# A change to a kernel

A Trainium2 kernel in Tile. Each change is traced through the code before it is run; then its result is given, and at the end why.

## The inputs

From the reference program:

~~~python
kernel_name = 'mk_adaln_d2_jaxref_r8_4f40ed'
~~~

The reference program's inputs, by name, type and shape:

~~~text
L0_attn_x: float32 [16, 512, 128]
L0_attn_w_attn: float32 [128, 384]
L0_attn_w_proj: float32 [128, 128]
L0_ffn_W_r: float32 [128, 128]
L0_ffn_W_k: float32 [128, 128]
L0_ffn_W_v: float32 [128, 128]
L0_ffn_mu_r: float32 [128]
L0_ffn_mu_k: float32 [128]
L0_c: float32 [16, 128]
L0_wmod: float32 [128, 768]
L1_attn_Wq: float32 [128, 128]
L1_attn_Wk: float32 [128, 128]
L1_attn_Wv: float32 [128, 128]
L1_attn_Wg: float32 [128, 128]
L1_attn_Wo: float32 [128, 128]
L1_attn_gn_w: float32 [128]
L1_attn_gn_b: float32 [128]
L1_ffn_Wqkv: float32 [384, 128]
L1_ffn_bqkv: float32 [384]
L1_ffn_Wo: float32 [128, 128]
L1_ffn_bo: float32 [128]
L1_ffn_g1: float32 [128]
L1_ffn_be1: float32 [128]
L1_ffn_g2: float32 [128]
L1_ffn_be2: float32 [128]
L1_ffn_Wg: float32 [8, 128]
L1_ffn_W1: float32 [8, 128, 512]
L1_ffn_b1: float32 [8, 512]
L1_ffn_W2: float32 [8, 512, 128]
L1_ffn_b2: float32 [8, 128]
L1_c: float32 [16, 128]
L1_wmod: float32 [128, 768]
~~~

## The kernel

This version passes the check below. Parts that the changes do not touch are left out, as marked.

~~~python
import math
from contextlib import ExitStack
import numpy as np
import concourse.bass as bass
import concourse.tile as tile
from concourse import mybir
from concourse._compat import with_exitstack
from concourse.masks import make_identity
F32 = mybir.dt.float32
BF16 = mybir.dt.bfloat16
U32, I32 = mybir.dt.uint32, mybir.dt.int32
AF = mybir.ActivationFunctionType
ALU = mybir.AluOpType
AX = mybir.AxisListType
P = 128
B, T, C = 16, 512, 128
NH, HD = 16, 8
MH, MD = 4, 32
# ... lines 19 to 27 stand in the diff
DEN_EPS = 1e-6
NEG = -1e30
NSLOT = B * T // P + NE - 1
REGION = B * T
R_X, R_G, R_RES, R_END = np.cumsum([0, C, C, C]).tolist()
E_W1, E_W2, E_NB1, E_OUT, E_END = np.cumsum([0, DF, DF, NFC, 1]).tolist()
NONE = 1e6
V_MUR, V_MUK, V_GNW, V_GNB, V_BQ, V_BK, V_BV, V_BO, V_G1, V_BE1, V_G2, V_BE2 = range(12)
V_B2 = 12
V_B1 = V_B2 + NE
NVEC = V_B1 + NE * NFC
A_C0, A_WMOD0, A_ATTN, A_PROJ, A_R, A_K, A_V, A_END = np.cumsum(
    [0, B, 6 * C, 3 * C, C, C, C, C]
).tolist()
B_C1, B_WMOD1, B_Q, B_K, B_V, B_G, B_O, B_QKV, B_O2, B_GATE, B_END = np.cumsum(
# ... lines 43 to 59 stand in the diff
    c[:, K_MASK : K_MASK + P] = np.where(same, f32(0.0), f32(NEG))
    inv_freq = f32(1.0) / f32(10000.0) ** (np.arange(0, HD, 2, dtype=f32) / f32(HD))
    freqs = inv_freq[r % (HD // 2)][:, None] * np.arange(T, dtype=f32)[None, :]
    gamma = 1.0 - 2.0 ** (-5.0 - (r // HD).astype(np.float64))
    decay = gamma[:, None] ** (np.arange(T, dtype=np.float64) - T // 2)[None, :]
    for a, by in enumerate((decay * HD**-0.5, 1.0 / decay)):
        c[:, K_COS + a * T : K_COS + (a + 1) * T] = np.cos(freqs) * by
        c[:, K_SIN + a * T : K_SIN + (a + 1) * T] = np.sin(freqs) * by
    c[:, K_TRI : K_TRI + P] = r[:, None] < r[None, :]
    group = np.arange(4 * NBLK)
    c[:, K_TOK : K_TOK + 4 * NBLK] = (r // GRP * T + r % GRP)[:, None] + GRP * group[None, :]
    c[:, K_ROW] = r
    c[:, K_FILL : K_FILL + T * B // P] = P * np.arange(T * B // P)
    c[:, K_REG : K_REG + NE] = REGION * np.arange(NE)
    c[:, K_EXP : K_EXP + NE] = np.arange(NE)
    return c
def overlapped(chains, width=2):
    chains, running = iter(chains), []
    while True:
        while len(running) < width and (chain := next(chains, None)) is not None:
            running.append(chain)
        if not running:
            return
        for chain in list(running):
            if next(chain, chain) is chain:
                running.remove(chain)
@with_exitstack
def tile_adaln(ctx: ExitStack, tc: tile.TileContext, x, wa, wb, vec, wex, const, out):
    nc = tc.nc
    mm = nc.tensor.matmul
    tt, ts = nc.vector.tensor_tensor, nc.vector.tensor_scalar
    stt = nc.vector.scalar_tensor_tensor
    cp = ctx.enter_context(tc.tile_pool(name="const", bufs=1))
    big = ctx.enter_context(tc.tile_pool(name="big", bufs=1))
    dp = ctx.enter_context(tc.tile_pool(name="dram", bufs=1, space=bass.MemoryType.DRAM))
    token_rows = dp.tile([B * T, R_END], F32, name="token_rows")
    wa_sb = cp.tile([P, A_END], F32, name="wa_sb")
    vec_sb = cp.tile([P, NVEC], F32, name="vec_sb")
    con = cp.tile([P, K_END], F32, name="con")
    wb_sb = cp.tile([P, B_END], F32, name="wb_sb")
    nc.scalar.dma_start(out=wa_sb, in_=wa)
# ... lines 101 to 122 stand in the diff
        return sb[:, at : at + n]
    def v(i):
        return vec_sb[:, i : i + 1]
    def groups(t):
        return t.rearrange("p (g m) -> p g m", m=P)
# ... lines 128 to 134 stand in the diff
    nc.gpsimd.memset(lneps, LN_EPS)
    eps4 = cp.tile([P, NG], F32, name="eps4")
    nc.gpsimd.memset(eps4, LN_EPS)
    power = cp.tile([P, NG], F32, name="power")
    nc.gpsimd.memset(power, -0.5)
    avg = cp.tile([P, P], F32, name="avg")
# ... lines 141 to 165 stand in the diff
    half = HD // 2
    ts(wrot_v[:, :, 0:half], wqk[:, :, half:HD], -1.0, None, ALU.mult)
    nc.vector.tensor_copy(wrot_v[:, :, half:HD], wqk[:, :, 0:half])
    t_ps = bank()
    nc.tensor.transpose(t_ps[:, 0:C], wcol(wb_sb, B_V), ident)
    wvt = cp.tile([P, C], F32, name="wvt")
    nc.vector.tensor_copy(wvt, t_ps[:, 0:C])
    cen_h = cp.tile([P, P], F32, name="cen_h")
    ts(cen_h, blk, -1.0 / HD, None, ALU.mult)
# ... lines 175 to 182 stand in the diff
    wmix = cp.tile([P, 2, 2, C], F32, name="wmix")
    for a, at in enumerate((A_R, A_K)):
        ts(wmix[:, a, 0], wcol(wa_sb, at), mu[:, a : a + 1], None, ALU.mult)
        ts(wmix[:, a, 1], wcol(wa_sb, at), omu[:, a : a + 1], None, ALU.mult)
    def modulation(sb, at_c, at_w, name):
        ct = sb[:, at_c : at_c + B]
        sg = cp.tile([P, B], F32, name=name + "_sg")
        nc.scalar.activation(sg, ct, AF.Sigmoid)
        tt(sg, sg, ct, ALU.mult)
        ps = bank()
        for i in range(6):
            mm(
                ps[:, i * B : (i + 1) * B],
                lhsT=sb[:, at_w + i * C : at_w + (i + 1) * C],
                rhs=sg,
                start=True,
                stop=True,
            )
        m = cp.tile([P, 6, B], F32, name=name)
        nc.vector.tensor_copy(m.rearrange("p i b -> p (i b)"), ps[:, : 6 * B])
        for i in (1, 4):
            ts(m[:, i, :], m[:, i, :], 1.0, None, ALU.add)
        for i in (2, 5):
            g = m[:, i, :]
            sign = cp.tile([P, B], F32, name=f"{name}_s{i}")
            ts(sign, g, 0.0, 2.0, ALU.is_ge, ALU.mult)
            ts(sign, sign, -1.0, None, ALU.add)
            size = cp.tile([P, B], F32, name=f"{name}_a{i}")
            stt(size, g, -1.0, g, ALU.mult, ALU.max)
            stt(g, size, 0.25, sign, ALU.max, ALU.mult)
        return m
    mod0 = modulation(wa_sb, A_C0, A_WMOD0, "mod0")
# ... lines 215 to 221 stand in the diff
            nc.vector.bn_stats(st[:, g, :], X[:, b, g, :])
        for g in range(NG):
            nc.vector.bn_aggr(mv[:, g, :], st[:, g, :])
        yield
        rs = wk.tile([P, NG], F32, tag="rs", name="rs")
# ... lines 227 to 236 stand in the diff
                ALU.subtract,
# ... lines 238 to 251 stand in the diff
            mm(
                groups(ps)[:, n, :],
                lhsT=gate[:, b : b + 1].to_broadcast([P, P]),
                rhs=ident,
                start=True,
                stop=True,
            )
        yield
        w = wk.tile([P, 4, C], F32, tag="gated", name="gated")
        for n, (wn, factor) in enumerate(
            (
                (wcol(wa_sb, A_PROJ), 1.0),
                (wcol(wa_sb, A_V), 0.5),
                (wcol(wb_sb, B_O), 0.5),
            )
        ):
            stt(w[:, n], wn, factor, groups(ps)[:, n, :], ALU.mult, ALU.mult)
        nc.scalar.copy(w[:, 3], groups(ps)[:, 3, :])
        yield
        return w
    def by_token(ps, src, w):
        for g in range(NG):
            mm(
                groups(ps)[:, g, :],
                lhsT=groups(src)[:, g, :],
                rhs=w,
# ... lines 278 to 467 stand in the diff
        r_ps = bank()
        for g in range(NG):
            for late in range(2):
                mm(
                    groups(r_ps)[:, g, :],
                    lhsT=hs[:, 1 - late + g * P : 1 - late + (g + 1) * P],
                    rhs=wmix[:, 0, late],
                    start=late == 0,
                    stop=late == 1,
                )
        k_ps = bank()
        for late in range(2):
            mm(
                k_ps,
                lhsT=wmix[:, 1, late],
                rhs=hs[:, 1 - late : 1 - late + T],
                start=late == 0,
                stop=late == 1,
            )
# ... lines 487 to 493 stand in the diff
        vp = bank()
        by_token(vp, ka, w[:, 1])
        yield
        stt(th, th, 1.0, vp, ALU.add, ALU.mult)
        yield
        xb = X[:, b].rearrange("p g c -> p (g c)")
        nc.gpsimd.tensor_tensor(xb, xb, th, ALU.add)
        yield
# ... lines 502 to 518 stand in the diff
        gate = work("th")
        nc.scalar.activation(gate, g_ps, AF.Tanh, scale=0.5)
# ... lines 521 to 559 stand in the diff
        yield from linear_attention(b, w)
        yield from channel_mix(b, w)
        yield from retention(b, w)
        res = work("xn")
        nc.gpsimd.tensor_tensor(
# ... lines 565 to 583 stand in the diff
    nc.gpsimd.memset(none, NONE)
    nc.sync.dma_start(out=order.rearrange("(p n) a -> p (n a)", p=P), in_=none)
    by_group = token_rows.rearrange("(s g n) k -> s n g k", s=B, n=GRP)
    ex = ep.tile([P, NE, E_END], F32, name="ex")
    nc.sync.dma_start(out=ex[:, :, 0 : E_NB1], in_=wex)
    nc.vector.tensor_scalar(
        ex[:, :, E_NB1 : E_OUT],
        vec_sb[:, V_B1 : V_B1 + NE * NFC].rearrange("p (e f) -> p e f", f=NFC),
        -1.0,
        None,
        ALU.mult,
    )
    eo = bank()
    for e in range(NE):
        for f in range(NFC):
            mm(
                eo[:, e : e + 1],
                lhsT=ex[:, e, E_W2 + f * C : E_W2 + (f + 1) * C],
                rhs=v(V_B1 + e * NFC + f),
                start=f == 0,
                stop=f == NFC - 1,
            )
    nc.vector.tensor_tensor(
        ex[:, :, E_OUT], eo[:, 0:NE], vec_sb[:, V_B2 : V_B2 + NE], ALU.add
    )
    wg = ep.tile([P, NE], F32, name="wg")
    nc.vector.tensor_scalar(wg, wcol(wb_sb, B_GATE, NE), v(V_G1), None, ALU.mult)
    wg_ps = bank()
    mm(wg_ps[:, 0:NE], lhsT=cen, rhs=wg, start=True, stop=True)
    mm(
        wg_ps[:, NE : 2 * NE],
        lhsT=v(V_BE1).to_broadcast([P, P]),
        rhs=wcol(wb_sb, B_GATE, NE),
        start=True,
        stop=True,
    )
    wgc = ep.tile([P, 2, NE], F32, name="wgc")
    nc.vector.tensor_copy(wgc.rearrange("p a e -> p (a e)"), wg_ps[:, 0 : 2 * NE])
    gg2 = ep.tile([P, B, GRP], F32, name="gg2")
    ts(
        gg2,
        mod1[:, 5, :].unsqueeze(2).to_broadcast([P, B, GRP]),
        v(V_G2),
        None,
        ALU.mult,
    )
    gg2_ps = bank()
    nc.tensor.transpose(gg2_ps[:, 0:P], gg2.rearrange("p s n -> p (s n)"), ident)
    rows = []
    for n in range(2):
        row = ep.tile([P, 4, R_RES], F32, name=f"row{n}")
        nc.vector.tensor_copy(
            row[:, :, R_G:R_RES], gg2_ps[:, 0:C].unsqueeze(1).to_broadcast([P, 4, C])
        )
        rows.append(row)
    tri = ep.tile([P, P], BF16, name="tri")
    nc.vector.tensor_copy(tri, wcol(con, K_TRI))
# ... lines 641 to 643 left out
    nc.vector.tensor_copy(cnt[:, :, 0], wcol(con, K_REG, NE))
# ... lines 645 to 647 left out
    def attention(i):
        h = H[:, i, :]
        qk_ps = banks()
        for a in range(2):
            mm(qk_ps[:, a, :], lhsT=wcol(wb_sb, B_QKV + a * C), rhs=h, start=True, stop=True)
        yield
        qk = work2("qk")
        nc.scalar.activation(qk[:, 0, :], qk_ps[:, 0, :], AF.Identity, bias=v(V_BQ))
        nc.vector.tensor_scalar(qk[:, 1, :], qk_ps[:, 1, :], v(V_BK), None, ALU.add)
        yield
        v_ps = bank()
        for g in range(4):
            mm(
                v_ps[:, g * P : (g + 1) * P],
                lhsT=h[:, g * P : (g + 1) * P],
                rhs=wcol(wb_sb, B_QKV + 2 * C),
# ... lines 664 to 667 left out
        vt = work("o")
        nc.scalar.copy(vt, v_ps)
        yield
        ot_ps = bank()
        for hp in range(2):
            s_ps = banks()
            for g in range(4):
                for a in range(2):
                    r0 = (2 * hp + a) * MD
                    mm(
                        s_ps[:, a, g * P : (g + 1) * P],
                        lhsT=qk[r0 : r0 + MD, 0, g * P : (g + 1) * P],
                        rhs=qk[r0 : r0 + MD, 1, g * P : (g + 1) * P],
# ... lines 681 to 684 left out
            sc = wk.tile([P, 8, P], F32, tag="kv", name="sc")
            nc.vector.scalar_tensor_tensor(
                sc,
                s_ps.rearrange("p a (g m) -> p (a g) m", m=P),
                1.0 / math.sqrt(MD),
                mask.unsqueeze(1).to_broadcast([P, 8, P]),
                ALU.mult,
                ALU.add,
            )
            yield
            top = wk.tile([P, 8], F32, tag="top", name="top")
            nc.vector.tensor_reduce(top, sc, AX.X, ALU.max)
            yield
            pr = wk.tile([P, 8, P], F32, tag="st", name="pr")
            nc.gpsimd.tensor_tensor(
                pr, sc, top.unsqueeze(2).to_broadcast([P, 8, P]), ALU.subtract
            )
            yield
            nc.scalar.activation(pr, pr, AF.Exp)
            yield
            tot = wk.tile([P, 8], F32, tag="tot", name="tot")
            nc.vector.tensor_reduce(tot, pr, AX.X, ALU.add)
            nc.vector.reciprocal(tot, tot)
            yield
            att = wk.tile([P, 8, P], F32, tag="qs", name="att")
            nc.gpsimd.tensor_tensor(
                att, pr, tot.unsqueeze(2).to_broadcast([P, 8, P]), ALU.mult
            )
            yield
            at_ps = p2.tile([P, 8, P], F32, tag="banks", name="at_ps")
            for n in range(8):
                nc.tensor.transpose(at_ps[:, n, :], att[:, n, :], ident)
            yield
            attT = wk.tile([P, 8, P], F32, tag="ex", name="attT")
            nc.vector.tensor_copy(attT[:, 0:4, :], at_ps[:, 0:4, :])
            nc.scalar.copy(attT[:, 4:8, :], at_ps[:, 4:8, :])
            yield
            for a in range(2):
                r0 = (2 * hp + a) * MD
                for g in range(4):
                    mm(
                        ot_ps[r0 : r0 + MD, g * P : (g + 1) * P],
                        lhsT=vt[:, g * P + r0 : g * P + r0 + MD],
# ... lines 728 to 732 left out
        o = work("y")
        nc.scalar.activation(o, ot_ps, AF.Identity, bias=v(V_BV))
        yield
        pr_ps = bank()
        mm(pr_ps, lhsT=wcol(wb_sb, B_O2), rhs=o, start=True, stop=True)
        yield
        nc.vector.scalar_tensor_tensor(h, pr_ps, v(V_BO), h, ALU.add, ALU.add)
    def small(shape, tag, dtype=F32):
        return wk.tile(shape, dtype, tag=tag, name=tag)
    def stats(pool, src, n, tag):
        st = pool.tile([P, n, 6], F32, tag=tag + "_st", name="st", bufs=3)
        mv = pool.tile([P, n, 2], F32, tag=tag + "_mv", name="mv", bufs=3)
        for g in range(n):
            nc.vector.bn_stats(st[:, g, :], src[:, g * C : (g + 1) * C])
# ... lines 747 to 749 left out
        rs = pool.tile([P, n], F32, tag=tag + "_rs", name="rs", bufs=3)
        nc.scalar.activation(rs, mv[:, :, 1], AF.Sqrt, bias=lneps)
        yield
        nc.vector.reciprocal(rs, rs)
        return mv, rs
    def route(i):
        r = H[:, i, :]
        row = rows[i % 2]
        t_ps = bank()
        for g in range(4):
            nc.tensor.transpose(t_ps[:, g * P : (g + 1) * P], r[:, g * P : (g + 1) * P], ident)
        lg = bank()
        for g in range(4):
            mm(
# ... lines 764 to 770 left out
        mv, rs = yield from stats(wk, t_ps, 4, "route")
        for g in range(4):
            nc.vector.tensor_scalar(
                row[:, g, R_X:R_G],
                t_ps[:, g * C : (g + 1) * C],
# ... lines 776 to 784 left out
        nc.vector.tensor_tensor(
            eq,
            lg[:, 0 : 4 * NE].rearrange("p (g e) -> p g e", e=NE),
            rs.unsqueeze(2).to_broadcast([P, 4, NE]),
            ALU.mult,
        )
        nc.vector.tensor_tensor(
            eq, eq, wgc[:, 1, :].unsqueeze(1).to_broadcast([P, 4, NE]), ALU.add
        )
        top = small([P, 4], "top4")
        nc.vector.tensor_reduce(top, eq, AX.X, ALU.max)
        yield
        nc.vector.tensor_tensor(
            eq, eq, top.unsqueeze(2).to_broadcast([P, 4, NE]), ALU.is_equal
        )
        nc.vector.tensor_tensor(
            eq, eq, wcol(con, K_RANK, NE).unsqueeze(1).to_broadcast([P, 4, NE]), ALU.mult
        )
        first = small([P, 4], "first")
        nc.vector.tensor_reduce(first, eq, AX.X, ALU.max)
        yield
        nc.vector.tensor_tensor(
            eq, eq, first.unsqueeze(2).to_broadcast([P, 4, NE]), ALU.is_equal
# ... lines 808 to 811 left out
        pos_ps = bank()
        hot_f = hot.rearrange("p g e -> p (g e)")
        mm(pos_ps[:, 0 : 4 * NE], lhsT=tri, rhs=hot_f, start=True, stop=True)
        mm(pos_ps[:, 4 * NE : 8 * NE], lhsT=ones, rhs=hot_f, start=True, stop=True)
# ... lines 816 to 820 left out
        nc.vector.tensor_tensor_scan(
# ... lines 822 to 826 left out
            ALU.add,
# ... lines 828 to 831 left out
        nc.vector.tensor_tensor(
# ... lines 833 to 835 left out
            ALU.add,
# ... lines 837 to 839 left out
        nc.vector.tensor_reduce(to, pos, AX.X, ALU.add)
# ... lines 841 to 843 left out
        for g in range(4):
            nc.gpsimd.indirect_dma_start(
                out=order,
                out_offset=bass.IndirectOffsetOnAxis(ap=idx[:, g : g + 1], axis=0),
                in_=con[:, K_TOK + 4 * i + g : K_TOK + 4 * i + g + 1],
                in_offset=None,
            )
    def attend_and_route(i):
        yield from attention(i)
        yield
        yield from route(i)
    overlapped(attend_and_route(i) for i in range(NBLK))
    psum.close()
    tp = ctx.enter_context(tc.tile_pool(name="tiles", bufs=1))
    sp = ctx.enter_context(tc.tile_pool(name="ps", bufs=2, space=bass.MemoryType.PSUM))
# ... lines 859 to 861 left out
    tt(count, cnt[:, :, 0], wcol(con, K_REG, NE), ALU.subtract)
    nfill = T * B // P
    fill = table([P, NE, nfill], "fill")
    tt(
        fill,
        count.unsqueeze(2).to_broadcast([P, NE, nfill]),
        wcol(con, K_FILL, nfill).unsqueeze(1).to_broadcast([P, NE, nfill]),
# ... lines 869 to 871 left out
    nc.vector.tensor_reduce(tiles, fill, AX.X, ALU.add)
# ... lines 873 to 875 left out
    nc.vector.tensor_tensor_scan(upto, one8, tiles, 0.0, ALU.mult, ALU.add)
    start = table([P, NE], "start")
    tt(start, upto, tiles, ALU.subtract)
    slot_n = con[:, K_ROW : K_ROW + 1]
    ind = table([P, NE], "ind")
    ts(ind, start, slot_n, None, ALU.is_le)
    tmp = table([P, NE], "tmp")
    ts(tmp, upto, slot_n, None, ALU.is_gt)
    tt(ind, ind, tmp, ALU.mult)
    of_slot = table([P, 3], "of_slot")
    tt(tmp, ind, wcol(con, K_EXP, NE), ALU.mult)
    nc.vector.tensor_reduce(of_slot[:, 0:1], tmp, AX.X, ALU.add)
    base = table([P, NE], "base")
    nc.vector.scalar_tensor_tensor(
        base, wcol(con, K_REG, NE), 1.0 / P, start, ALU.mult, ALU.subtract
    )
    ts(base, base, slot_n, None, ALU.add)
    tt(tmp, ind, base, ALU.mult)
    nc.vector.tensor_reduce(of_slot[:, 1:2], tmp, AX.X, ALU.add)
    nc.vector.tensor_reduce(of_slot[:, 2:3], ind, AX.X, ALU.add)
# ... lines 896 to 898 left out
    nc.gpsimd.indirect_dma_start(
# ... lines 900 to 902 left out
        in_offset=bass.IndirectOffsetOnAxis(ap=line[0:NSLOT], axis=0),
    )
    unused = table([P, 1], "unused")
    ts(unused, of_slot[:, 2:3], -NONE, NONE, ALU.mult, ALU.add)
    ts(listed[0:NSLOT], listed[0:NSLOT], unused[0:NSLOT], None, ALU.max)
    list_ps = sp.tile([P, P], F32, tag="x_ps", name="list_ps")
    nc.tensor.transpose(list_ps[:, 0:NSLOT], listed[0:NSLOT], ident[0:NSLOT, 0:NSLOT])
# ... lines 910 to 912 left out
    ts(take, list_ps[:, 0:NSLOT], float(B * T - 1), None, ALU.min)
    e_ps = sp.tile([P, P], F32, tag="a_ps", name="e_ps")
    nc.tensor.transpose(e_ps[0:1, :], of_slot[:, 0:1], ident)
# ... lines 916 to 918 left out
    def expert_tile(s):
        x_in = tp.tile([P, R_END], F32, tag="x_in", name="x_in", bufs=4)
        nc.gpsimd.indirect_dma_start(
# ... lines 922 to 924 left out
            in_offset=bass.IndirectOffsetOnAxis(ap=take[:, s : s + 1], axis=0),
        )
        e = nc.scalar.value_load(expert_i[0:1, s : s + 1], min_val=0, max_val=NE - 1)
        w = tp.tile([P, E_END], F32, tag="w", name="w", bufs=3)
        nc.scalar.copy(w, ex[:, bass.ds(e, 1), :].rearrange("p a k -> p (a k)"))
        yield
        x_ps = sp.tile([P, P], F32, tag="x_ps", name="x_ps")
        nc.tensor.transpose(x_ps, x_in[:, R_X:R_G], ident)
        yield
        y = tp.tile([P, P], F32, tag="y", name="y", bufs=3)
        nc.scalar.activation(y, x_ps, AF.Identity, bias=v(V_BE1), scale=v(V_G1))
        yield
        h_ps = sp.tile([P, NFC, P], F32, tag="h_ps", name="h_ps")
        for f in range(NFC):
            mm(
# ... lines 940 to 946 left out
        hid = tp.tile([P, NFC, P], F32, tag="hid", name="hid", bufs=3)
        tt(hid, h_ps, w[:, E_NB1:E_OUT].unsqueeze(2).to_broadcast([P, NFC, P]), ALU.max)
        yield
        o_ps = sp.tile([P, P], F32, tag="o_ps", name="o_ps")
        for f in range(NFC):
            mm(
                o_ps,
                lhsT=w[:, E_W2 + f * C : E_W2 + (f + 1) * C],
# ... lines 955 to 959 left out
        acc = tp.tile([P, P], F32, tag="acc", name="acc", bufs=3)
        nc.vector.scalar_tensor_tensor(acc, o_ps, w[:, E_OUT:E_END], y, ALU.add, ALU.add)
# ... lines 962 to 980 left out
    overlapped((expert_tile(s) for s in range(NSLOT)), width=4)
def kernel(**inputs):
# ... lines 983 to 986 left out
        return np.ascontiguousarray(np.concatenate(columns, axis=1))
# ... lines 988 to 1045 left out
    args = [
        nc.dram_tensor(
# ... lines 1048 to 1051 left out
    args.append(nc.dram_tensor("out_x", (B, T, C), F32, kind="ExternalOutput").ap())
# ... lines 1053 to 1058 left out
~~~

## The check

Each version is built for the chip and then run in the instruction-level simulator with its race detector on. The run must end, and the outputs must be finite and agree with the reference within bounds. A version can fail by a data race, a semaphore race, a deadlock, NaN or inf, wrong values, a read of memory that it has not written, or a refusal by the build. The simulator fills memory that was never written with NaN and refuses most reads of bytes that still belong to an earlier tile. Tile gives a tile its slot at its first write; tiles of one tag take their slots in the order in which the code first writes them, while other ready work may be reordered; a deadlock over slots is found when the kernel is built.

## Change 1, to the kernel above

~~~diff
--- before.py
+++ after.py
@@ -19,9 +19,11 @@
 NE, DF = 8, 512
 NFC = DF // P
 NBLK = 16
-CH = 64
+CH = 32
 NCH = T // CH
 NG = T // P
+NC = P // CH
+HV = HD + 1
 RG, RH = 4, 4
 GRP = 8
 LN_EPS = 1e-5
@@ -43,17 +45,17 @@
     [0, B, 6 * C, C, C, C, C, C, 3 * C, C, NE]
 ).tolist()
 (
-    K_BLK, K_HEAD, K_CAUSAL, K_RANK, K_MASK, K_COS, K_SIN, K_TRI, K_TOK, K_ROW, K_FILL, K_REG,
+    K_BLK, K_HEAD9, K_CAUSAL, K_RANK, K_MASK, K_COS, K_SIN, K_TRI, K_TOK, K_ROW, K_FILL, K_REG,
     K_EXP, K_END,
 ) = np.cumsum(
-    [0, P, NH, CH, NE, P, 2 * T, 2 * T, P, 4 * NBLK, 1, T * B // P, NE, NE]
+    [0, P, NH * HV, CH, NE, P, 2 * T, 2 * T, P, 4 * NBLK, 1, T * B // P, NE, NE]
 ).tolist()
 def constants():
     f32 = np.float32
     c = np.zeros((P, K_END), f32)
     r = np.arange(P)
     c[:, K_BLK : K_BLK + P] = r[:, None] // HD == r[None, :] // HD
-    c[:, K_HEAD : K_HEAD + NH] = r[:, None] // HD == np.arange(NH)[None, :]
+    c[:, K_HEAD9 : K_HEAD9 + NH * HV] = r[:, None] // HD == np.arange(NH * HV)[None, :] // HV
     c[:, K_CAUSAL : K_CAUSAL + CH] = r[:, None] % CH <= np.arange(CH)[None, :]
     c[:, K_RANK : K_RANK + NE] = NE - np.arange(NE, dtype=f32)
     same = r[:, None] % GRP == r[None, :] % GRP
@@ -101,22 +103,16 @@
     nc.scalar.dma_start(out=con, in_=const)
     nc.scalar.dma_start(out=vec_sb, in_=vec)
     nc.scalar.dma_start(out=wb_sb, in_=wb)
-    H = big.tile([P, B, T], F32, name="H")
-    Hg = H.rearrange("p b t -> p (b t)").rearrange("p (g s n) -> p g s n", s=B, n=GRP)
     blocks = ExitStack()
     wk = blocks.enter_context(tc.tile_pool(name="work", bufs=2))
     rp = blocks.enter_context(tc.tile_pool(name="rec", bufs=1))
-    p2 = blocks.enter_context(tc.tile_pool(name="ps2", bufs=3, space=bass.MemoryType.PSUM))
-    p1 = blocks.enter_context(tc.tile_pool(name="ps1", bufs=2, space=bass.MemoryType.PSUM))
+    p4 = blocks.enter_context(tc.tile_pool(name="ps4", bufs=1, space=bass.MemoryType.PSUM))
+    p1 = blocks.enter_context(tc.tile_pool(name="ps1", bufs=4, space=bass.MemoryType.PSUM))
     def bank():
         return p1.tile([P, T], F32, tag="bank", name="bank")
-    def banks():
-        return p2.tile([P, 2, T], F32, tag="banks", name="banks")
     def work(tag, bufs=2):
         return wk.tile([P, T], F32, tag=tag, name=tag, bufs=bufs)
-    def work2(tag, bufs=2):
-        return wk.tile([P, 2, T], F32, tag=tag, name=tag, bufs=bufs)
-    X = rp.tile([P, B, NG, C], F32, name="X")
+    X = big.tile([P, B, NG, C], F32, name="X")
     for b in range(B):
         nc.sync.dma_start(out=X[:, b], in_=x[b].rearrange("(g p) c -> p g c", p=P))
     def wcol(sb, at, n=C):
@@ -128,7 +124,7 @@
     ident = cp.tile([P, P], F32, name="ident")
     make_identity(nc, ident)
     blk = wcol(con, K_BLK)
-    head = wcol(con, K_HEAD, NH)
+    head9 = wcol(con, K_HEAD9, NH * HV)
     causal = wcol(con, K_CAUSAL, CH)
     mask = wcol(con, K_MASK)
     lneps = cp.tile([P, 1], F32, name="lneps")
@@ -141,25 +137,35 @@
     nc.gpsimd.memset(avg, 1.0 / C)
     cen = cp.tile([P, P], F32, name="cen")
     tt(cen, ident, avg, ALU.subtract)
-    avg_head = cp.tile([P, NH], F32, name="avg_head")
-    ts(avg_head, head, 1.0 / HD, None, ALU.mult)
-    keep = rp.tile([P, T], F32, name="keep")
+    keep = rp.tile([P, RH * HV, NCH], F32, name="keep")
     nc.gpsimd.memset(keep, 1.0)
-    nc.gpsimd.memset(keep[:, 0:1], 0.0)
-    keep_ch = rp.tile([P, RH * HD, NCH], F32, name="keep_ch")
-    nc.gpsimd.memset(keep_ch, 1.0)
-    nc.gpsimd.memset(keep_ch[:, :, 0:1], 0.0)
-    q_heads, v_heads, shifted = [], [], []
+    nc.gpsimd.memset(keep[:, :, 0:1], 0.0)
+    k_heads, v_heads, v_chunks, values, shifted = [], [], [], [], []
     for n in range(2):
-        t = rp.tile([P, RH, T], F32, name=f"q_heads{n}")
+        t = rp.tile([P, NCH, RH, CH], F32, name=f"k_heads{n}")
         nc.gpsimd.memset(t, 0.0)
-        q_heads.append(t)
-        t = rp.tile([P, NG, RG, RH, RH * HD], F32, name=f"v_heads{n}")
+        k_heads.append(t)
+        t = rp.tile([P, NG, NC, RH, RG * HV], F32, name=f"v_heads{n}")
         nc.vector.memset(t, 0.0)
         v_heads.append(t)
+        t = rp.tile([P, NG, RH, RG, HV], F32, name=f"values{n}")
+        nc.gpsimd.memset(t, 1.0)
+        values.append(t)
         t = rp.tile([P, T + 1], F32, name=f"shifted{n}")
         nc.gpsimd.memset(t[:, 0:1], 0.0)
         shifted.append(t)
+    for n in range(1):
+        t = rp.tile([P, NG, NC, RH, RG * HV], F32, name=f"v_chunks{n}")
+        nc.vector.memset(t, 0.0)
+        v_chunks.append(t)
+    def heads_inside(dst, w):
+        for r in range(RG):
+            nc.vector.tensor_copy(
+                dst.rearrange("p (a r d) -> p a r d", a=RH, r=RG)[:, :, r, :],
+                w[:, r * RH * HD : (r + 1) * RH * HD].rearrange("p (a d) -> p a d", d=HD),
+            )
+    wv0 = cp.tile([P, C], F32, name="wv0")
+    heads_inside(wv0, wcol(wa_sb, A_ATTN + 2 * C))
     wrot = cp.tile([P, 2, P], F32, name="wrot")
     wqk = wcol(wb_sb, B_Q, 2 * C).rearrange("p (n d) -> p n d", d=HD)
     wrot_v = wrot.rearrange("p a (h d) -> p (a h) d", d=HD)
@@ -175,8 +181,8 @@
     tt(cen_h, cen_h, ident, ALU.add)
     wv_ps = bank()
     mm(wv_ps[:, 0:C], lhsT=wvt, rhs=cen_h, start=True, stop=True)
-    wvc = cp.tile([P, C], F32, name="wvc")
-    nc.vector.tensor_copy(wvc, wv_ps[:, 0:C])
+    wv1 = cp.tile([P, C], F32, name="wv1")
+    heads_inside(wv1, wv_ps[:, 0:C])
     mu = vec_sb[:, V_MUR : V_MUK + 1]
     omu = cp.tile([P, 2], F32, name="omu")
     ts(omu, mu, -1.0, 1.0, ALU.mult, ALU.add)
@@ -215,7 +221,7 @@
     mod1 = modulation(wb_sb, B_C1, B_WMOD1, "mod1")
     gbe2 = cp.tile([P, B], F32, name="gbe2")
     ts(gbe2, mod1[:, 5, :], v(V_BE2), None, ALU.mult)
-    def norm(b, m, i, dst, like=lambda t: t):
+    def normed(b, xn):
         st = wk.tile([P, NG, 6], F32, tag="st", name="st")
         mv = wk.tile([P, NG, 2], F32, tag="mv", name="mv")
         for g in range(NG):
@@ -227,10 +233,9 @@
         nc.gpsimd.tensor_tensor(rs, mv[:, :, 1], eps4, ALU.add)
         nc.gpsimd.tensor_tensor(rs, rs, power, ALU.pow)
         yield
-        xn = work("xn")
         for g in range(NG):
             ts(
-                groups(xn)[:, g, :],
+                xn[:, g, :],
                 X[:, b, g, :],
                 mv[:, g, 0:1],
                 rs[:, g : g + 1],
@@ -238,14 +243,19 @@
                 ALU.mult,
             )
         yield
+    def turned(xn, b, m, i, dst, like=lambda t: t):
         ps = bank()
         for g in range(NG):
-            nc.tensor.transpose(groups(ps)[:, g, :], groups(xn)[:, g, :], ident)
+            nc.tensor.transpose(groups(ps)[:, g, :], xn[:, g, :], ident)
         yield
         nc.scalar.activation(
             dst, like(ps), AF.Identity, bias=m[:, i, b : b + 1], scale=m[:, i + 1, b : b + 1]
         )
         yield
+    def norm(b, m, i, dst):
+        xn = groups(work("xn"))
+        yield from normed(b, xn)
+        yield from turned(xn, b, m, i, dst)
     def gated_weights(b):
         ps = bank()
         for n, gate in enumerate((mod0[:, 2], mod0[:, 5], mod1[:, 2], gbe2)):
@@ -278,190 +288,177 @@
                 start=True,
                 stop=True,
             )
-    def spread(ps, per_head):
-        wide = work("kt")
-        nc.gpsimd.tensor_copy(
-            wide.rearrange("p (n d) -> p n d", d=HD),
-            per_head.unsqueeze(2).to_broadcast([P, NG * NH, HD]),
-        )
-        yield
-        for g in range(NG):
-            nc.tensor.transpose(groups(ps)[:, g, :], groups(wide)[:, g, :], ident)
     def attended(b, h, q, k, wv):
-        qh, vh = q_heads[b % 2], v_heads[b % 2]
+        kh, vh, vc, vt = k_heads[b % 2], v_heads[b % 2], v_chunks[0], values[b % 2]
         for n in range(NH):
             rows = slice(n * HD, (n + 1) * HD)
-            nc.sync.dma_start(out=qh[rows, n % RH, :], in_=q[rows, :])
+            nc.sync.dma_start(
+                out=kh[rows, :, n % RH, :], in_=k[rows, :].rearrange("p (c s) -> p c s", s=CH)
+            )
+        v_ps = bank()
+        by_token(v_ps, h, wv)
+        yield
+        nc.scalar.copy(
+            vt.rearrange("p g a r d -> p (g a r) d")[:, :, 0:HD],
+            v_ps.rearrange("p (n d) -> p n d", d=HD),
+        )
+        for c in range(NC):
+            rows = slice(c * CH, (c + 1) * CH)
+            nc.sync.dma_start(
+                out=vc[rows, :, c].rearrange("p g a k -> p g (a k)"),
+                in_=vt[rows].rearrange("p g a r d -> p g (a r d)"),
+            )
+            for a in range(RH):
+                nc.sync.dma_start(
+                    out=vh[a * CH : (a + 1) * CH, :, c, a, :],
+                    in_=vt[rows, :, a].rearrange("p g r d -> p g (r d)"),
+                )
         kt_ps = bank()
         for g in range(NG):
             nc.tensor.transpose(groups(kt_ps)[:, g, :], groups(k)[:, g, :], ident)
         yield
         kt = work("kt")
         nc.scalar.copy(kt, kt_ps)
-        v_ps = bank()
-        by_token(v_ps, h, wv)
-        yield
-        own = bass.AP(
-            tensor=vh.tensor,
-            offset=vh.offset,
-            ap=[vh.ap[0], [RH * RH * HD, NG * RG], [RH * HD + HD, RH], [1, HD]],
-        )
-        nc.scalar.copy(own, v_ps.rearrange("p (n a d) -> p n a d", a=RH, d=HD))
-        yield
-        nd = banks()
-        for g in range(NG):
+        yield
+        s_ps = p4.tile([P, RG, T], F32, tag="scores", name="scores")
+        for c in range(NCH):
             for r in range(RG):
-                for c in range(2):
-                    rows = slice(c * CH, (c + 1) * CH)
+                rows = slice(r * 32, (r + 1) * 32)
+                mm(
+                    s_ps[:, r, c * CH : (c + 1) * CH],
+                    lhsT=kh[rows, c].rearrange("p a s -> p (a s)"),
+                    rhs=q[rows, c * CH : (c + 1) * CH],
+                    start=True,
+                    stop=True,
+                )
+        yield
+        sc = wk.tile([P, RG, NCH, CH], F32, tag="sc", name="sc")
+        for n in range(2):
+            tt(
+                sc[:, 2 * n : 2 * n + 2].rearrange("p r c t -> p (r c) t"),
+                s_ps[:, 2 * n : 2 * n + 2].rearrange("p r (c t) -> p (r c) t", t=CH),
+                causal.unsqueeze(1).to_broadcast([P, 2 * NCH, CH]),
+                ALU.mult,
+            )
+        yield
+        added = wk.tile([P, RH * HV, NCH], F32, tag="added", name="added", bufs=1)
+        for g0 in range(0, NG, 2):
+            d_ps = bank()
+            for g in range(2):
+                for r in range(RG):
+                    n0 = g * NC * RH * HV
                     mm(
-                        nd[r * 32 : (r + 1) * 32, c, T // 2 + g * 32 : T // 2 + (g + 1) * 32],
-                        lhsT=groups(kt)[rows, g, r * 32 : (r + 1) * 32],
-                        rhs=bass.AP(
-                            tensor=vh.tensor,
-                            offset=vh[rows, g, r].offset,
-                            ap=[vh[rows].ap[0], [RH * HD + HD, RH], [1, HD]],
-                        ),
+                        d_ps[r * 32 : (r + 1) * 32, n0 : n0 + NC * RH * HV],
+                        lhsT=groups(kt)[:, g0 + g, r * 32 : (r + 1) * 32],
+                        rhs=vc[:, g0 + g]
+                        .rearrange("p c a k -> p (c a) k")[:, :, r * HV : (r + 1) * HV],
                         start=True,
                         stop=True,
                     )
-        yield
-        added = wk.tile([P, RH * HD, NCH], F32, tag="added", name="added")
-        nc.scalar.copy(
-            added.rearrange("p j (g c) -> p c g j", c=2),
-            nd[:, :, T // 2 : T // 2 + NG * 32].rearrange("p c (g j) -> p c g j", j=32),
-        )
-        yield
-        inc = wk.tile([P, RH * HD, NCH], F32, tag="inc", name="inc")
+            yield
+            nc.scalar.copy(
+                added.rearrange("p j c -> p c j")[:, g0 * NC : (g0 + 2) * NC, :],
+                d_ps[:, 0 : 2 * NC * RH * HV].rearrange("p (c j) -> p c j", j=RH * HV),
+            )
+        yield
+        inc = wk.tile([P, RH * HV, NCH], F32, tag="inc", name="inc", bufs=1)
         nc.vector.tensor_tensor_scan(
             inc.rearrange("p j n -> p (j n)"),
-            keep_ch.rearrange("p j n -> p (j n)"),
+            keep.rearrange("p j n -> p (j n)"),
             added.rearrange("p j n -> p (j n)"),
             0.0,
             ALU.mult,
             ALU.add,
         )
         yield
-        state = wk.tile([P, NCH - 1, RG, RH * HD], F32, tag="state", name="state")
+        state = wk.tile([P, NCH - 1, RG, RH * HV], F32, tag="state", name="state", bufs=1)
         nc.gpsimd.tensor_tensor(
             state,
             inc[:, :, 0 : NCH - 1]
             .rearrange("p j n -> p n j")
             .unsqueeze(2)
-            .to_broadcast([P, NCH - 1, RG, RH * HD]),
-            blk.rearrange("p (r j) -> p r j", r=RG)
+            .to_broadcast([P, NCH - 1, RG, RH * HV]),
+            head9.rearrange("p (r j) -> p r j", r=RG)
             .unsqueeze(1)
-            .to_broadcast([P, NCH - 1, RG, RH * HD]),
+            .to_broadcast([P, NCH - 1, RG, RH * HV]),
             ALU.mult,
         )
         yield
+        halves = []
         for g0 in range(0, NG, 2):
-            for r0 in range(0, RG, 2):
-                s_ps = banks()
-                for g in range(2):
-                    for r in range(2):
-                        for c in range(2):
-                            t0 = (g0 + g) * P + c * CH
-                            rows = slice((r0 + r) * 32, (r0 + r + 1) * 32)
-                            mm(
-                                s_ps[
-                                    c * CH : (c + 1) * CH, r, g * RH * CH : (g + 1) * RH * CH
-                                ].rearrange("p (a t) -> p a t", a=RH),
-                                lhsT=k[rows, t0 : t0 + CH],
-                                rhs=qh[rows, :, t0 : t0 + CH],
-                                start=True,
-                                stop=True,
-                            )
-                yield
-                sc = wk.tile([P, 2, 2, RH, CH], F32, tag="sc", name="sc", bufs=3)
-                tt(
-                    sc.rearrange("p r g a t -> p (r g a) t"),
-                    s_ps.rearrange("p r (n t) -> p (r n) t", t=CH),
-                    causal.unsqueeze(1).to_broadcast([P, 4 * RH, CH]),
-                    ALU.mult,
-                )
-                yield
-                for g in range(2):
-                    for r in range(2):
-                        for c in range(2):
-                            n = 2 * (g0 + g) + c
-                            cols = slice((r0 + r) * 32, (r0 + r + 1) * 32)
-                            rows = slice(c * CH, (c + 1) * CH)
-                            acc = nd[cols, c, (g0 + g) * CH : (g0 + g + 1) * CH]
-                            if n:
-                                mm(
-                                    acc,
-                                    lhsT=state[:, n - 1, r0 + r],
-                                    rhs=q[:, n * CH : (n + 1) * CH],
-                                    start=True,
-                                    stop=False,
-                                )
-                            for a in range(RH):
-                                mm(
-                                    acc,
-                                    lhsT=vh[rows, g0 + g, r0 + r, a],
-                                    rhs=sc[rows, r, g, a],
-                                    start=n == 0 and a == 0,
-                                    stop=a == RH - 1,
-                                )
-                yield
-        return nd
-    def in_order(t):
-        return t.rearrange("p (g c t) -> p g c t", g=NG, c=2)
-    def chunks(nd):
-        return nd[:, :, 0 : T // 2].rearrange("p c (g t) -> p g c t", g=NG)
+            o_ps = bank()
+            for g in range(2):
+                for c in range(NC):
+                    n = NC * (g0 + g) + c
+                    if n:
+                        mm(
+                            o_ps[c * CH : (c + 1) * CH, g * NH * HV : (g + 1) * NH * HV],
+                            lhsT=q[:, n * CH : (n + 1) * CH],
+                            rhs=state[:, n - 1].rearrange("p r j -> p (r j)"),
+                            start=True,
+                            stop=False,
+                        )
+                for r in range(RG):
+                    for c in range(NC):
+                        n = NC * (g0 + g) + c
+                        n0 = g * NH * HV + r * RH * HV
+                        mm(
+                            o_ps[c * CH : (c + 1) * CH, n0 : n0 + RH * HV],
+                            lhsT=sc[:, r, n],
+                            rhs=vh[:, g0 + g, c, :, r * HV : (r + 1) * HV],
+                            start=n == 0,
+                            stop=True,
+                        )
+            halves.append(o_ps[:, 0 : 2 * NH * HV].rearrange("p (n k) -> p n k", k=HV))
+            yield
+        return halves
+    def closed(b, y, w, finish):
+        y_ps = bank()
+        for g in range(NG):
+            nc.tensor.transpose(groups(y_ps)[:, g, :], groups(y)[:, g, :], ident)
+        yield
+        yt = work("kt")
+        yield from finish(yt, y_ps)
+        yield
+        pr = bank()
+        by_token(pr, yt, w)
+        yield
+        xb = X[:, b].rearrange("p g c -> p (g c)")
+        tt(xb, xb, pr, ALU.add)
+        yield
     def linear_attention(b, w):
         h = work("h")
         yield from norm(b, mod0, 0, h)
-        qk_ps = banks()
+        qk_ps = [bank(), bank()]
         for a in range(2):
-            mm(qk_ps[:, a], lhsT=wcol(wa_sb, A_ATTN + a * C), rhs=h, start=True, stop=True)
-        yield
-        ex = work2("ex")
-        nc.scalar.activation(ex, qk_ps, AF.Relu, scale=-1.0)
-        yield
-        nc.scalar.activation(ex, ex, AF.Exp, scale=-1.0)
-        yield
-        qk = work2("qk")
-        stt(
-            qk.rearrange("p a t -> p (a t)"),
-            qk_ps.rearrange("p a t -> p (a t)"),
-            0.0,
-            ex.rearrange("p a t -> p (a t)"),
-            ALU.max,
-            ALU.add,
-        )
-        q, k = qk[:, 0, :], qk[:, 1, :]
-        yield
-        zs = work("zs")
-        nc.vector.tensor_tensor_scan(zs, keep, k, 0.0, ALU.mult, ALU.add)
-        nc.gpsimd.tensor_tensor(zs, zs, q, ALU.mult)
-        nd = yield from attended(b, h, q, k, wcol(wa_sb, A_ATTN + 2 * C))
-        num = work("num")
-        nc.scalar.copy(in_order(num), chunks(nd))
-        den = bank()
-        for g in range(NG):
-            mm(
-                den[:, g * NH : (g + 1) * NH],
-                lhsT=groups(zs)[:, g, :],
-                rhs=head,
-                start=True,
-                stop=True,
-            )
-        yield
-        rd = wk.tile([P, NG * NH], F32, tag="rd", name="rd")
-        ts(rd, den[:, 0 : NG * NH], DEN_EPS, None, ALU.add)
-        nc.vector.reciprocal(rd, rd)
-        yield
-        rd_ps = bank()
-        yield from spread(rd_ps, rd)
-        yield
-        tt(num, num, rd_ps, ALU.mult)
-        yield
-        pr = bank()
-        by_token(pr, num, w[:, 0])
-        yield
-        tt(X[:, b].rearrange("p g c -> p (g c)"), X[:, b].rearrange("p g c -> p (g c)"), pr, ALU.add)
-        yield
+            mm(qk_ps[a], lhsT=wcol(wa_sb, A_ATTN + a * C), rhs=h, start=True, stop=True)
+        yield
+        qk = []
+        for a in range(2):
+            ex = work("ex")
+            nc.scalar.activation(ex, qk_ps[a], AF.Relu, scale=-1.0)
+            nc.scalar.activation(ex, ex, AF.Exp, scale=-1.0)
+            t = work("qk"[a])
+            stt(t, qk_ps[a], 0.0, ex, ALU.max, ALU.add)
+            qk.append(t)
+        yield
+        halves = yield from attended(b, h, *qk, wv0)
+        y = work("y")
+        for n, o in enumerate(halves):
+            rd = wk.tile([P, 2 * NH], F32, tag="rd", name="rd")
+            ts(rd, o[:, :, HD], DEN_EPS, None, ALU.add)
+            nc.vector.reciprocal(rd, rd)
+            tt(
+                y[:, n * 2 * C : (n + 1) * 2 * C].rearrange("p (n d) -> p n d", d=HD),
+                o[:, :, 0:HD],
+                rd.unsqueeze(2).to_broadcast([P, 2 * NH, HD]),
+                ALU.mult,
+            )
+        yield
+        def finish(yt, y_ps):
+            nc.scalar.copy(yt, y_ps)
+            yield
+        yield from closed(b, y, w[:, 0], finish)
     def channel_mix(b, w):
         hs = shifted[b % 2]
         yield from norm(b, mod0, 3, hs[:, 1 : T + 1])
@@ -487,7 +484,7 @@
         yield
         th = work("th")
         nc.scalar.activation(th, r_ps, AF.Tanh, scale=0.5)
-        ka = work("zs")
+        ka = work("kt")
         nc.scalar.activation(ka, k_ps, AF.Relu)
         nc.scalar.activation(ka, ka, AF.Square)
         yield
@@ -502,17 +499,19 @@
     def retention(b, w):
         h = work("h")
         yield from norm(b, mod1, 0, h)
-        qk_ps, rot_ps = banks(), banks()
+        qk = []
         for a in range(2):
-            mm(qk_ps[:, a], lhsT=wcol(wb_sb, B_Q + a * C), rhs=h, start=True, stop=True)
-        for a in range(2):
-            mm(rot_ps[:, a], lhsT=wrot[:, a, :], rhs=h, start=True, stop=True)
-        yield
-        qk, rot = work2("qk"), work2("ex")
-        tt(qk, qk_ps, wcol(con, K_COS, 2 * T).rearrange("p (a t) -> p a t", a=2), ALU.mult)
-        tt(rot, rot_ps, wcol(con, K_SIN, 2 * T).rearrange("p (a t) -> p a t", a=2), ALU.mult)
-        yield
-        nc.gpsimd.tensor_tensor(qk, qk, rot, ALU.add)
+            ps = bank()
+            mm(ps, lhsT=wcol(wb_sb, B_Q + a * C), rhs=h, start=True, stop=True)
+            rot_ps = bank()
+            mm(rot_ps, lhsT=wrot[:, a, :], rhs=h, start=True, stop=True)
+            yield
+            t, rot = work("qk"[a]), work("ex")
+            tt(t, ps, wcol(con, K_COS + a * T, T), ALU.mult)
+            tt(rot, rot_ps, wcol(con, K_SIN + a * T, T), ALU.mult)
+            yield
+            nc.gpsimd.tensor_tensor(t, t, rot, ALU.add)
+            qk.append(t)
         g_ps = bank()
         mm(g_ps, lhsT=wcol(wb_sb, B_G), rhs=h, start=True, stop=True)
         yield
@@ -521,39 +520,23 @@
         yield
         stt(gate, gate, 1.0, g_ps, ALU.add, ALU.mult)
         yield
-        nd = yield from attended(b, h, qk[:, 0, :], qk[:, 1, :], wvc)
-        sq = work("zs")
-        nc.scalar.activation(in_order(sq), chunks(nd), AF.Square)
-        num = work("num")
-        nc.scalar.activation(in_order(num), chunks(nd), AF.Copy, scale=v(V_GNW))
-        yield
-        var = bank()
-        for g in range(NG):
-            mm(
-                var[:, g * NH : (g + 1) * NH],
-                lhsT=groups(sq)[:, g, :],
-                rhs=avg_head,
-                start=True,
-                stop=True,
-            )
-        yield
-        rd = wk.tile([P, NG * NH], F32, tag="rd", name="rd")
-        nc.scalar.activation(rd, var[:, 0 : NG * NH], AF.Sqrt, bias=lneps)
-        yield
-        nc.vector.reciprocal(rd, rd)
-        yield
-        rs_ps = bank()
-        yield from spread(rs_ps, rd)
-        yield
-        tt(num, num, rs_ps, ALU.mult)
-        stt(num, num, v(V_GNB), gate, ALU.add, ALU.mult)
-        yield
-        pr = bank()
-        by_token(pr, num, w[:, 2])
-        yield
-        xb = X[:, b].rearrange("p g c -> p (g c)")
-        tt(xb, xb, pr, ALU.add)
-        yield
+        halves = yield from attended(b, h, *qk, wv1)
+        y = work("y")
+        for n, o in enumerate(halves):
+            yv = y[:, n * 2 * C : (n + 1) * 2 * C].rearrange("p (n d) -> p n d", d=HD)
+            nc.scalar.activation(yv, o[:, :, 0:HD], AF.Square)
+            rd = wk.tile([P, 2 * NH], F32, tag="rd", name="rd")
+            nc.vector.tensor_reduce(rd, yv, AX.X, ALU.add)
+            nc.scalar.activation(rd, rd, AF.Sqrt, bias=lneps, scale=1.0 / HD)
+            nc.vector.reciprocal(rd, rd)
+            tt(yv, o[:, :, 0:HD], rd.unsqueeze(2).to_broadcast([P, 2 * NH, HD]), ALU.mult)
+        yield
+        def finish(yt, y_ps):
+            nc.scalar.activation(yt, y_ps, AF.Identity, bias=v(V_GNB), scale=v(V_GNW))
+            yield
+            tt(yt, yt, gate, ALU.mult)
+            yield
+        yield from closed(b, y, w[:, 2], finish)
     by_time = token_rows.rearrange("(s g p) k -> s p g k", s=B, p=P)
     def both_layers(b):
         w = yield from gated_weights(b)
@@ -565,19 +548,31 @@
             groups(res), X[:, b], w[:, 3].unsqueeze(1).to_broadcast([P, NG, C]), ALU.add
         )
         nc.sync.dma_start(out=by_time[b, :, :, R_RES:R_END], in_=groups(res))
-        yield from norm(
+        yield
+        yield from normed(b, X[:, b])
+    overlapped(both_layers(b) for b in range(B))
+    blocks.close()
+    H = big.tile([P, B, T], F32, name="H")
+    Hg = H.rearrange("p b t -> p (b t)").rearrange("p (g s n) -> p g s n", s=B, n=GRP)
+    psum = ExitStack()
+    wk = psum.enter_context(tc.tile_pool(name="work2", bufs=2))
+    p2 = psum.enter_context(tc.tile_pool(name="ps2b", bufs=2, space=bass.MemoryType.PSUM))
+    p1 = psum.enter_context(tc.tile_pool(name="ps1b", bufs=4, space=bass.MemoryType.PSUM))
+    def banks():
+        return p2.tile([P, 2, T], F32, tag="banks", name="banks")
+    def work2(tag, bufs=2):
+        return wk.tile([P, 2, T], F32, tag=tag, name=tag, bufs=bufs)
+    overlapped(
+        turned(
+            X[:, b],
             b,
             mod1,
             3,
             Hg[:, :, b, :],
             like=lambda t: t.rearrange("p (g n) -> p g n", n=GRP),
         )
-    overlapped(both_layers(b) for b in range(B))
-    blocks.close()
-    psum = ExitStack()
-    wk = psum.enter_context(tc.tile_pool(name="work2", bufs=2))
-    p2 = psum.enter_context(tc.tile_pool(name="ps2b", bufs=2, space=bass.MemoryType.PSUM))
-    p1 = psum.enter_context(tc.tile_pool(name="ps1b", bufs=4, space=bass.MemoryType.PSUM))
+        for b in range(B)
+    )
     ep = ctx.enter_context(tc.tile_pool(name="experts", bufs=1, side="right"))
     order = dp.tile([NE * REGION, 1], F32, name="order")
     none = ep.tile([P, NE * REGION // P], F32, name="none")
~~~

### Trace

1. The hunks, in order.
- Constants: `CH = 32`, `NCH = 16`, new `NC = 4`, `HV = 9`. `K_HEAD9` is 144 columns wide.
- Pools: `X` moves to `big`, `H` is created later. PSUM becomes `p4` (tag `scores`, bufs 1) and `p1` (tag `bank`, bufs 4).
- Persistent tiles: `keep` and `v_heads` ×2 are resized; new are `k_heads` ×2, `values` ×2 and `v_chunks` ×1.
- Weights: `heads_inside`, `wv0`, `wv1`.
- `norm` is split into `normed` and `turned`.
- `attended` is rewritten: tags `sc` (2), `added`, `inc`, `state` (1 each), `scores`, `bank`.
- `closed` is new, and `linear_attention` and `retention` change to single banks.
- `both_layers` ends with `normed(b, X[:, b])`. After `blocks.close()`, `H`, new pools and the `turned` chains follow.

2. PSUM space. `scores` is [128, 4, 512] fp32 = 8192 B = 4 banks. `bank` is 4 × 1. The total is 8 of 8. Later `ps2b` takes 2 × 2 and `ps1b` 4, again 8. Space closes.

3. SBUF in the block phase. `X` 32768 B, `con` 2761 × 4 = 11044, `wa_sb` 6720, `wb_sb` 7776. In `rec`: 2304 + 16384 + 18432 + 4608 + 4104 + 9216 = 55048. `work`: about eight 2 KiB tags × 2 = 32768, `sc` 16384, `state` 8640, `added` and `inc` 4608, `gated` 4096. With small weights the sum is near 190 KB, well below 208 KiB.

4. Score matmuls. Row group r writes only `s_ps[:, r, ...]`, which is bank r. The Trainium skill's PSUM page warns of two row tiles writing one bank; here each has its own. `lhsT` is [32, 128], `rhs` [32, 32], output [128, 32]. Legal.

5. Do the layouts agree? `heads_inside` sends head r*4+a to position (a, r). `vt` is therefore [g, a, r, 9], with the ninth column left at 1.0. `vh` partitions a*32.. hold head column a, so `lhsT=sc[:, r, n]` against `vh[:, g0 + g, c, :, r*9:(r+1)*9]` gives [32, 36] in (a, d) order. `state` is masked by `head9` to [128, 144], again natural head order. `d_ps` uses 2 × 144 = 288 columns. The shapes agree.

6. Accumulation flags in `o_ps`. For g=0, c=1 the state matmul has start=True on columns 0:144, quadrant 1; four accumulating matmuls follow, r=0..3. Only afterwards does g=1 start again in that quadrant. For n=0, each r starts its own 36 columns and nothing is later added. As to the bits alone, those cleared late hurt nothing in these matmuls.

7. How do two chains interleave? `overlapped` fills `running` to 2, then calls `next` once on each. Both chains have the same yields, finish in the same pass and are replaced together. So chain 0 (A) and chain 1 (B) are traced in exact lockstep: A step k, B step k, A step k+1.

8. `v_chunks` under lockstep. `vc` is `v_chunks[0]` for every b, while `kh`, `vh`, `vt` use `b % 2`. At one step A traces its four DMAs into `vc[rows, :, c]`, then B traces its own four into the same bytes. Only steps later does A trace `rhs=vc[:, g0 + g]`. Dependencies follow traced order, so A's reads come after B's writes. A would form `added` from A's keys and B's values. No semaphore is missing; the data are the other batch's. If the program is built, every even b gets wrong states in both attentions. This is a definite fault of values.

9. `scores` with one slot. A's matmuls, then B's. B's first write waits for A's two `tt` reads into `sc`, which need nothing from B. `sc` has two slots. No cycle.

10. `added` and `inc` with one slot. Bank order is A.d0, B.d0, A.d1, B.d1. B's first copy into `added` waits for A's scan, which needs A.d1; A.d1's bank precedes B.d1 and needs only `kt` and `vc`. B.`inc` waits for A.`state` to be written, which needs the old `state` gone. For the first round it is empty. This advances.

11. `state` with one slot. Traced order:
- step k: A writes A.state, then B writes B.state;
- step k+1: A.o0 = `bank()` for g0=0, B.o0;
- step k+2: A.o1 for g0=2, B.o1.

A.state is read by `rhs=state[:, n - 1]` for n=1..7 in A.o0 and n=8..15 in A.o1. Its slot is free only after A.o1's matmuls. B.state, a gpsimd `tensor_tensor`, waits for that slot.

12. Can A.o1 run before B.o0? Both are of tag `bank`, and tiles of one tag are first written in code order: A.o0, B.o0, A.o1. B.o0's first write in code: g=0, c=0 gives n=0 and `if n:` skips; c=1 gives n=1, a matmul reading B.state[:, 0]. So:
- B.state waits for A.state's release;
- that release waits for A.o1's matmuls;
- A.o1's first write waits for B.o0's first write;
- B.o0's first write waits for B.state.

The cycle is closed, and four bank slots do not help, since order rather than count blocks it.

13. Might another matmul open B.o0? The n=0 matmuls (r=0..3, c=0) need no state. They stand after the three state matmuls of g=0 and write the same bank on the same engine, where queue order is kept. On that reading the first write remains the c=1 matmul. This is the one soft point, whether an n=0 matmul could be issued first; if the cycle did open, step 8 would decide.

14. Remaining places. `normed(b, X[:, b])` overwrites `X[:, b]` after `res` reads it, in traced order. `turned` calls `bank()`, which finds the rebound `p1`. `H` is written by `turned` for all b before `attention`. GpSimd operands (`state`, `keep`, `rs`) are all in SBUF. `rd` has two slots and two short uses in each attention of a chain.

15. Weighing. At least two faults stand: the slot cycle among `state` (bufs=1) and `bank` across the lockstep chains, and the shared `v_chunks[0]` overwritten before its reader. The cycle would be met while the build schedules the first pair of batches, before any value exists. The forecast is a deadlock over slots at build, with wrong values as the runner-up.

Verdict before the run: it deadlocks (chance of passing: 3 in 100).

### Result

The version was refused by the build.

~~~text
ValueError: Not enough space for pool "rec" with 53.8125 kb per partition, max_allocated=0 in MemoryType.SB. There was 45.09375 kb per partition left
  Pool allocated at kernel.py:108
  line 1049, in kernel: tile_adaln(tc, *args)
~~~

## Why change 1 failed

Another version passed the same check. Against the failing version (the hunks that bear on the fault; 12 others are left out):

~~~diff
--- before.py
+++ after.py
@@ -108,8 +108,8 @@
     rp = blocks.enter_context(tc.tile_pool(name="rec", bufs=1))
     p4 = blocks.enter_context(tc.tile_pool(name="ps4", bufs=1, space=bass.MemoryType.PSUM))
     p1 = blocks.enter_context(tc.tile_pool(name="ps1", bufs=4, space=bass.MemoryType.PSUM))
-    def bank():
-        return p1.tile([P, T], F32, tag="bank", name="bank")
+    def bank(b=0):
+        return p1.tile([P, T], F32, tag=f"bank{b % 2}", name="bank", bufs=2)
     def work(tag, bufs=2):
         return wk.tile([P, T], F32, tag=tag, name=tag, bufs=bufs)
     X = big.tile([P, B, NG, C], F32, name="X")
@@ -154,7 +154,7 @@
         t = rp.tile([P, T + 1], F32, name=f"shifted{n}")
         nc.gpsimd.memset(t[:, 0:1], 0.0)
         shifted.append(t)
-    for n in range(1):
+    for n in range(2):
         t = rp.tile([P, NG, NC, RH, RG * HV], F32, name=f"v_chunks{n}")
         nc.vector.memset(t, 0.0)
         v_chunks.append(t)
@@ -289,13 +289,13 @@
                 stop=True,
             )
     def attended(b, h, q, k, wv):
-        kh, vh, vc, vt = k_heads[b % 2], v_heads[b % 2], v_chunks[0], values[b % 2]
+        kh, vh, vc, vt = k_heads[b % 2], v_heads[b % 2], v_chunks[b % 2], values[b % 2]
         for n in range(NH):
             rows = slice(n * HD, (n + 1) * HD)
             nc.sync.dma_start(
                 out=kh[rows, :, n % RH, :], in_=k[rows, :].rearrange("p (c s) -> p c s", s=CH)
             )
-        v_ps = bank()
+        v_ps = bank(b)
         by_token(v_ps, h, wv)
         yield
         nc.scalar.copy(
@@ -341,9 +340,9 @@
                 ALU.mult,
             )
         yield
-        added = wk.tile([P, RH * HV, NCH], F32, tag="added", name="added", bufs=1)
+        added = wk.tile([P, RH * HV, NCH], F32, tag="added", name="added")
         for g0 in range(0, NG, 2):
-            d_ps = bank()
+            d_ps = bank(b)
             for g in range(2):
                 for r in range(RG):
                     n0 = g * NC * RH * HV
@@ -361,7 +360,7 @@
                 d_ps[:, 0 : 2 * NC * RH * HV].rearrange("p (c j) -> p c j", j=RH * HV),
             )
         yield
-        inc = wk.tile([P, RH * HV, NCH], F32, tag="inc", name="inc", bufs=1)
+        inc = wk.tile([P, RH * HV, NCH], F32, tag="inc", name="inc")
         nc.vector.tensor_tensor_scan(
             inc.rearrange("p j n -> p (j n)"),
             keep.rearrange("p j n -> p (j n)"),
@@ -371,7 +370,7 @@
             ALU.add,
         )
         yield
-        state = wk.tile([P, NCH - 1, RG, RH * HV], F32, tag="state", name="state", bufs=1)
+        state = wk.tile([P, NCH - 1, RG, RH * HV], F32, tag="state", name="state")
         nc.gpsimd.tensor_tensor(
             state,
             inc[:, :, 0 : NCH - 1]
@@ -552,12 +551,15 @@
         yield from normed(b, X[:, b])
     overlapped(both_layers(b) for b in range(B))
     blocks.close()
-    H = big.tile([P, B, T], F32, name="H")
+    late = ctx.enter_context(tc.tile_pool(name="late", bufs=1))
+    H = late.tile([P, B, T], F32, name="H")
     Hg = H.rearrange("p b t -> p (b t)").rearrange("p (g s n) -> p g s n", s=B, n=GRP)
     psum = ExitStack()
     wk = psum.enter_context(tc.tile_pool(name="work2", bufs=2))
     p2 = psum.enter_context(tc.tile_pool(name="ps2b", bufs=2, space=bass.MemoryType.PSUM))
     p1 = psum.enter_context(tc.tile_pool(name="ps1b", bufs=4, space=bass.MemoryType.PSUM))
+    def bank(b=0):
+        return p1.tile([P, T], F32, tag="bank", name="bank")
     def banks():
         return p2.tile([P, 2, T], F32, tag="banks", name="banks")
     def work2(tag, bufs=2):
~~~

`H = big.tile([P, B, T], F32, name="H")` now stands after `blocks.close()`, but it still belongs to `big`, as the moved `X` now does too. The message fits a pool that reserves all its tiles for its whole life: `big` takes 32768 + 32768 B = 64 KiB per partition while `work` and `rec` are also open.

`rec` needs 2304 (`keep`) + 16384 (`k_heads`) + 18432 (`v_heads`) + 4608 (`values`) + 9216 (`v_chunks`) + 2 × 2080 (`shifted`, padded) = 55104 B. That is exactly the message's 53.8125 KiB, against 45.09375 left, so it is 8.71875 KiB short.

The earlier kernel also held `X` (in `rec`) and `H` together. It fitted because the rest of `rec` was 40000 B, which is 15104 B less.

The cure is `late`, opened after `blocks.close()`, with `H = late.tile(...)`. It frees 32 KiB during the blocks. The repair also spends 9 KiB on a second `v_chunks` and 13248 B on second slots for `added`, `inc` and `state`. By the printed hunks that leaves 64.15625 KiB for a `rec` of 62.8125, and that version was built and passed. The rule comes from the message and the code; 208 KiB usable is the Trainium skill's SBUF figure.

On a chip. The build refuses this version, so no program exists and nothing reaches a chip.

The trace in hindsight. Step 3 went wrong. It lists "`X` 32768 B" and ends at "near 190 KB, well below 208 KiB", assuming that creating `H` later delays its space. `H` is a tile of `big`, which opens before `work` and `rec` and never closes before the end.

The step's own items sum to 179852 B. With `H` they make 212620 B, only about 200 B under the limit of about 212,800. The printed 512-byte weights (`wvt`, `wv0`, `wv1`, `cen_h`, `ident`, `avg`, `cen`), `wrot` and `wmix` add 6656 B and pass the limit. Its `rec` figure of 55048 lacks only 56 B of padding.

Step 15's claim that the slot cycle is met first is false: the pool did not fit. The cycle of steps 11 and 12 is not run; the passing version has two `state` slots and separate `bank0` and `bank1` tags. Step 8's overwritten `v_chunks[0]` is sound by the traced order but not run; the passing version uses `v_chunks[b % 2]`.

To carry over. When a change moves a tile's creation past the close of other pools, check which pool owns it: in a pool that opened earlier, its bytes still count beside the pools that have closed. Sum SBUF with every tile of each open pool, including those created later.
